# A change to a kernel

A Trainium2 kernel in raw Bass. Each change is traced through the code before it is run; then its result is given, and at the end why.

## The inputs

From the reference program:

~~~python
kernel_name = 'mk_decoder_postln_d2_seqx_r8_702ef8'
~~~

The reference program's inputs, by name, type and shape:

~~~text
x: float32 [16, 100, 128]
ctx_1024: float32 [16, 1444, 128]
_lenS2: int32 [16]
L0_attn_decay: float32 [128]
L0_attn_Wr: float32 [128, 128]
L0_attn_br: float32 [128]
L0_attn_Wg: float32 [128, 128]
L0_attn_bg: float32 [128]
L0_attn_Wo: float32 [128, 128]
L0_attn_bo: float32 [128]
L0_attn_ln_w: float32 [128]
L0_attn_ln_b: float32 [128]
L0_xattn_Wq: float32 [128, 1024]
L0_xattn_Wk: float32 [128, 1024]
L0_xattn_Wv: float32 [128, 1024]
L0_xattn_Wo: float32 [1024, 128]
L0_xattn_q_norm_w: float32 [64]
L0_xattn_k_norm_w: float32 [64]
L0_ffn_router_weight: float32 [8, 128]
L0_ffn_router_bias: float32 [8]
L0_ffn_gate_up_proj: float32 [8, 128, 512]
L0_ffn_gate_up_bias: float32 [8, 512]
L0_ffn_down_proj: float32 [8, 256, 128]
L0_ffn_down_bias: float32 [8, 128]
L1_attn_Wq: float32 [128, 128]
L1_attn_bq: float32 [128]
L1_attn_Wk: float32 [128, 128]
L1_attn_bk: float32 [128]
L1_attn_Wv: float32 [128, 128]
L1_attn_bv: float32 [128]
L1_attn_Wo: float32 [128, 128]
L1_attn_bo: float32 [128]
L1_xattn_Wq: float32 [16, 128, 8]
L1_xattn_bq: float32 [16, 8]
L1_xattn_Wk: float32 [16, 128, 8]
L1_xattn_bk: float32 [16, 8]
L1_xattn_Wv: float32 [16, 128, 8]
L1_xattn_bv: float32 [16, 8]
L1_xattn_Wo: float32 [128, 128]
L1_xattn_bo: float32 [128]
L1_ffn_gate_w: float32 [128, 8]
L1_ffn_gate_b: float32 [8]
L1_ffn_W1: float32 [8, 128, 512]
L1_ffn_b1: float32 [8, 512]
L1_ffn_W2: float32 [8, 512, 128]
L1_ffn_b2: float32 [8, 128]
~~~

## The kernel

This version passes the check below. Parts that the changes do not touch are left out, as marked.

~~~python
from contextlib import ExitStack
import concourse.bass as bass
from concourse import mybir
ALU = mybir.AluOpType
# ... lines 5 to 10 stand in the diff
T = B * L
S = 1444
CH = 12
SP_FULL = S // CH
SP_MAX = SP_FULL + 1
HEADS = 16
HD0 = 64
HD1 = 8
# ... lines 19 to 24 stand in the diff
def rows(c):
    return SP_MAX if c < S % CH else SP_FULL
def off(c):
    return SP_FULL * c + min(c, S % CH)
class Net:
    def __init__(self, nc):
        self.nc = nc
        self.ctx = ExitStack()
    def __enter__(self):
# ... lines 34 to 37 left out
    def sb(self, name, shape, dt=F32):
        return self.ctx.enter_context(self.nc.sbuf_tensor(name, shape, dt))
    def ps(self, name, n=1):
        return self.ctx.enter_context(self.nc.psum_tensor(name, [128, n, 512], F32))
    def sem(self, name):
        return self.ctx.enter_context(self.nc.semaphore(name))
def over_heads(col, n):
    p, m = col.shape
    return col.unsqueeze(2).to_broadcast([p, m, n])
def norm_tokens(nc, tag, k, x, xT=None, gain=None, shift=None, out=None):
    with Net(nc) as n:
# ... lines 49 to 56 left out
        block = n.ctx.enter_context(nc.Block())
        @block.vector
        def _(dve):
            for b in range(B):
                dve.bn_stats(stats[:, b, :], x[:, b, :]).then_inc(s_stat, 1)
            for b in range(B):
                dve.wait_ge(s_stat, 2 * B * c + b + 1)
                dve.bn_aggr(mv[:, b, :], stats[:, b, :]).then_inc(s_stat, 1)
            dve.wait_ge(s_sd, c + 1)
            dve.reciprocal(rstd[:, :], sd[:, :]).then_inc(s_rstd, 1)
            dve.wait_ge(s_rstd, c + 1)
            for b in range(B):
                dve.tensor_scalar(x[:, b, :], x[:, b, :], mv[:, b, 0:1], rstd[:, b:b + 1],
                                  ALU.subtract, ALU.mult).then_inc(s_norm, 1)
        @block.scalar
        def _(act):
            act.wait_ge(s_stat, 2 * B * (c + 1))
            act.activation(sd[:, :], mv[:, :, 1], ACT.Sqrt, bias=k["eps"][0:L, 0:1]).then_inc(s_sd, 1)
            if xT is not None:
                for g in range(4):
                    act.wait_ge(s_turn, 4 * c + g + 1)
                    src = turned[:, g, 0:4 * L]
                    dst = xT[:, 4 * g * L:4 * (g + 1) * L]
                    if gain is None:
                        act.activation(dst, src, ACT.Copy).then_inc(s_evac, 1)
                    else:
                        act.activation(dst, src, ACT.Identity, bias=shift, scale=gain).then_inc(s_evac, 1)
        if xT is not None:
            @block.tensor
            def _(pe):
                for b in range(B):
                    pe.wait_ge(s_norm, B * c + b + 1)
                    t = pe.transpose(turned[:, b // 4, (b % 4) * L:(b % 4 + 1) * L], x[:, b, :],
                                     k["ident"][0:L, 0:L])
                    if b % 4 == 3:
                        t.then_inc(s_turn, 1)
        if out is not None:
            @block.sync
            def _(sp):
                sp.wait_ge(s_norm, B * (c + 1))
                sp.dma_start(out, x[:, :, :]).then_inc(s_out, 16)
                sp.wait_ge(s_out, 16)
def load_weights(nc, a, k, pairs):
    with Net(nc) as n:
        s_load = n.sem("s_load")
        s_const = n.sem("s_const")
        block = n.ctx.enter_context(nc.Block())
        @block.sync
        def _(sp):
            for dst, src in pairs[0::2]:
                sp.dma_start(dst, src).then_inc(s_load, 16)
            sp.wait_ge(s_load, 16 * len(pairs))
        @block.scalar
        def _(act):
            for dst, src in pairs[1::2]:
                act.dma_start(dst, src).then_inc(s_load, 16)
        @block.vector
# ... lines 114 to 120 stand in the diff
        block = n.ctx.enter_context(nc.Block())
        @block.sync
        def _(sp):
            for dst, src in pairs:
                sp.dma_start(dst, src).then_inc(s_load, 16)
            sp.wait_ge(s_load, 16 * len(pairs))
def recurrence(nc, k, x_steps, hidden):
    with Net(nc) as n:
        forget = n.sb("forget", [D, 1])
# ... lines 130 to 145 left out
        block = n.ctx.enter_context(nc.Block())
# ... lines 147 to 162 left out
        def _(act):
            act.activation(forget[:, :], k["decay"][:, :], ACT.Sigmoid).then_inc(s_gate, 1)
            for g in range(4):
                act.wait_ge(s_z, g + 1)
                act.activation(z[:, g * TG:(g + 1) * TG, :].rearrange("p t b -> p (t b)"),
                               zp[:, g, 0:TG * B], ACT.Sigmoid, bias=k["bg"][:, 0:1]).then_inc(s_gate, 1)
        @block.vector
        def _(dve):
            dve.tensor_scalar(c[:, :, :], xs[:, :, :], k["br"][:, 0:1], None, ALU.subtract).then_inc(s_pre, 1)
            dve.wait_ge(s_gate, 1)
            dve.tensor_scalar(negkeep[:, :], forget[:, :], -1.0, None, ALU.add).then_inc(s_pre, 1)
            dve.wait_ge(s_gate, 5)
            dve.wait_ge(s_pre, 2)
            dve.tensor_scalar(z[:, :, :], z[:, :, :], negkeep[:, 0:1], None, ALU.mult).then_inc(s_pre, 1)
            dve.wait_ge(s_pre, 3)
            dve.scalar_tensor_tensor(out=c[:, :, :].rearrange("p t b -> p (t b)"),
                                     in0=z[:, :, :].rearrange("p t b -> p (t b)"), scalar=-1.0,
                                     in1=c[:, :, :].rearrange("p t b -> p (t b)"),
                                     op0=ALU.mult, op1=ALU.mult).then_inc(s_pre, 1)
# ... lines 182 to 185 left out
            def step(t, p):
                dve.wait_ge(s_h, t)
                dve.scalar_tensor_tensor(out=w[:, p, :], in0=hidden[:, bass.ds(t - 1, 1), :].rearrange("p t b -> p (t b)"),
                                         scalar=forget[:, 0:1],
                                         in1=c[:, bass.ds(t, 1), :].rearrange("p t b -> p (t b)"),
                                         op0=ALU.mult, op1=ALU.add).then_inc(s_w, 1)
                dve.wait_ge(s_pred, t)
                dve.tensor_tensor(m[:, p, :], pred[:, p, 0:B],
                                  z[:, bass.ds(t, 1), :].rearrange("p t b -> p (t b)"), ALU.mult).then_inc(s_m, 1)
                dve.wait_ge(s_m, t + 1)
                dve.wait_ge(s_w, t + 1)
                dve.tensor_tensor(hidden[:, bass.ds(t, 1), :].rearrange("p t b -> p (t b)"), w[:, p, :], m[:, p, :],
                                  ALU.add).then_inc(s_h, 1)
# ... lines 199 to 207 left out
        block = n.ctx.enter_context(nc.Block())
        @block.tensor
        def _(pe):
            for b in range(B):
                t = pe.transpose(turned[0:L, b // 4, (b % 4) * D:(b % 4 + 1) * D], hidden[:, :, b],
                                 k["ident"][:, :])
                if b % 4 == 3:
                    t.then_inc(s_turn, 1)
        @block.vector
        def _(dve):
            for g in range(4):
                dve.wait_ge(s_turn, g + 1)
                dve.tensor_copy(y[:, 4 * g:4 * g + 4, :].rearrange("l b d -> l (b d)"),
                                turned[0:L, g, :]).then_inc(s_evac, 1)
def project_add(nc, k, tag, inT, weight, bias_row, x):
    with Net(nc) as n:
# ... lines 224 to 227 left out
        block = n.ctx.enter_context(nc.Block())
        @block.tensor
        def _(pe):
            for b in range(B):
                t = pe.matmul(prod[0:L, b // 4, (b % 4) * D:(b % 4 + 1) * D], inT[:, b * L:(b + 1) * L],
                              weight, start=True, stop=True)
                if b % 4 == 3:
                    t.then_inc(s_prod, 1)
        @block.vector
        def _(dve):
            dve.tensor_tensor(x[:, :, :], x[:, :, :], bias_row.unsqueeze(1).to_broadcast([L, B, D]),
                              ALU.add).then_inc(s_bias, 1)
            dve.wait_ge(s_bias, c + 1)
            for g in range(4):
                dve.wait_ge(s_prod, 4 * c + g + 1)
                xg = x[:, 4 * g:4 * g + 4, :].rearrange("l b d -> l (b d)")
                dve.tensor_tensor(xg, xg, prod[0:L, g, :], ALU.add).then_inc(s_add, 1)
def fold_weights(nc, k, wkT, wvT, wo, wkq, wvo):
    with Net(nc) as n:
# ... lines 247 to 257 left out
        block = n.ctx.enter_context(nc.Block())
        @block.tensor
        def _(pe):
            for r in range(4):
                for h in range(4 * r, 4 * r + 4):
                    j, bank = h % 2, h % 2 + 2 * (r % 2)
                    if r >= 2 and h < 4 * r + 2:
                        pe.wait_ge(s_evac, 2 * (r - 2) + 1 + j)
                    t = pe.matmul(prod[:, bank, (h // 2 % 2) * D:(h // 2 % 2 + 1) * D],
                                  wvT[64 * j:64 * j + 64, h // 2, :], wo[64 * j:64 * j + 64, h // 2, :],
                                  start=True, stop=True)
                t.then_inc(s_wvo, 1)
        @block.vector
        def _(dve):
            dve.tensor_tensor(norm_w[:, :], k["qnw"][:, :], k["knw"][:, :], ALU.mult).then_inc(s_nw, 1)
            dve.wait_ge(s_nw, 1)
            dve.tensor_scalar(wkq[:, :, :], wkT[:, :, :], norm_w[:, 0:1], HD0 ** -0.5, ALU.mult,
                              ALU.mult).then_inc(s_wkq, 1)
            dve.tensor_tensor(norm_row[:, :], k["qnw_row"][0:SP_MAX, :], k["knw_row"][0:SP_MAX, :],
                              ALU.mult).then_inc(s_cap, 1)
            dve.wait_ge(s_cap, 1)
            dve.tensor_reduce(cap[:, :], norm_row[:, :], AX_X, ALU.max, apply_absolute_value=True).then_inc(s_cap, 1)
            dve.tensor_copy(len_f[:, :], k["lens"][:, :]).then_inc(s_cap, 1)
            dve.wait_ge(s_cap, 3)
            dve.tensor_scalar(cap[:, :], cap[:, :], HD0 ** 0.5, None, ALU.mult).then_inc(s_cap, 1)
            mask = k["mask_bias"]
            dve.tensor_tensor(mask[:, :, :], k["row_of"][:, :].unsqueeze(1).to_broadcast([SP_MAX, B, CH]),
                              over_heads(len_f[:, :], CH), ALU.is_ge).then_inc(s_mask, 1)
            dve.wait_ge(s_mask, 1)
            dve.wait_ge(s_cap, 4)
            dve.tensor_scalar(mask[:, :, :], mask[:, :, :], MASKED, cap[:, 0:1], ALU.mult,
                              ALU.subtract).then_inc(s_mask, 1)
# ... lines 290 to 295 left out
def cross_attention_0(nc, k, ctxT_d, ctxN_d, x, xT, wq, wk, wkq, wvo):
    NS = 2 * CH
    with Net(nc) as n:
# ... lines 299 to 304 left out
        bias = [n.sb(f"bias{u}", [SP_MAX, CH]) for u in range(2)]
# ... lines 306 to 312 left out
        qblk = n.sb("qblk", [D, HEADS // 2, 2, L])
# ... lines 314 to 317 left out
        rden = n.sb("rden", [D, HALF])
        onorm = n.sb("onorm", [D, HALF])
        ring = n.ps("ring", 4)
        pvb = n.ps("pvb", 2)
# ... lines 322 to 343 left out
        s_pv = n.sem("s_pv")
# ... lines 345 to 355 left out
        def unit(b, i):
            if isinstance(b, int) and b >= B - 1 and i > 0 or isinstance(b, int) and b >= B:
                return UNITS * B + (1 if b == B - 1 else 2)  - 1
            return UNITS * (b + 1) + i - 1
        def twice(b, i):
            return 3 if isinstance(b, int) and b == -1 and i == 8 else 1
        block = n.ctx.enter_context(nc.Block())
        @block.sync
        def _(sp):
            def load(b, u):
                sp.dma_start(ctxT[u][:, :], ctxT_d[bass.ds(b, 1), :, :].rearrange("b d s -> (b d) s"))\
                  .then_inc(s_ctx[u], 16)
                sp.dma_start(ctxN[u][0:SP_FULL, :, :].rearrange("p c d -> p (c d)"),
                             ctxN_d[bass.ds(b, 1), 0:SP_FULL * CH * D].rearrange("b (p n) -> (b p) n", p=SP_FULL))\
                  .then_inc(s_ctx[u], 16)
                sp.dma_start(ctxN[u][SP_FULL:SP_MAX, 0:S % CH, :].rearrange("p c d -> p (c d)"),
                             ctxN_d[bass.ds(b, 1), SP_FULL * CH * D:S * D]).then_inc(s_ctx[u], 16)
            load(0, 0)
            load(1, 1)
            with sp.Fori(0, (B - 2) // 2) as i:
                for u in range(2):
                    sp.wait_ge(s_pv, NS * (2 * i + u + 1))
                    load(2 * i + u + 2, u)
        def batches(eng, batch):
            batch(0, 0, 1, tail=False)
            with eng.Fori(0, (B - 2) // 2) as i:
                batch(2 * i + 1, 1, i + 2)
                batch(2 * i + 2, 0, i + 2)
            batch(B - 1, 1, 0, prep=False)
        @block.tensor
        def _(pe):
# ... lines 387 to 433 left out
            def score(b, u, s):
                half, c = s // CH, s % CH
# ... lines 436 to 453 left out
            def batch(b, u, nth, prep=True, tail=True):
# ... lines 455 to 488 left out
        def _(act):
# ... lines 490 to 503 left out
            def batch(b, u, nth, prep=True, tail=True):
                for s in range(NS):
# ... lines 506 to 510 left out
                    act.activation(p[s % 4][0:r, :], p[s % 4][0:r, :], ACT.Exp,
                                   bias=bias[u][0:r, c:c + 1]).then_inc(s_exp, 1)
# ... lines 513 to 524 left out
        def _(pool):
# ... lines 526 to 532 left out
            def batch(b, u, nth, prep=True, tail=True):
                for s in range(NS):
                    half, c = s // CH, s % CH
# ... lines 536 to 557 left out
        def _(dve):
# ... lines 559 to 576 left out
            def take_turned(b, i):
                dve.wait_ge(s_qunit, unit(b, i) + 1)
                src = qb[:, 0, 0:4 * L].rearrange("p (a l) -> p a l", a=4)
# ... lines 580 to 594 left out
            def scale_scores(b, u, s):
                half, c = s // CH, s % CH
# ... lines 597 to 629 left out
            def batch(b, u, nth, prep=True, tail=True):
# ... lines 631 to 688 left out
def route(nc, tag, k, x, xT, router, router_row, down_bias, share, pair_softmax):
    with Net(nc) as n:
# ... lines 691 to 693 left out
        m1, pick, m2, den, rden, gap, egap = [t(v, False) for v in ("m1", "pick", "m2", "den", "rden", "gap", "egap")]
# ... lines 695 to 706 left out
        block = n.ctx.enter_context(nc.Block())
# ... lines 708 to 726 left out
        def _(act):
            if pair_softmax:
                act.wait_ge(s_v, 9)
                act.activation(egap[:, :], gap[:, :], ACT.Exp).then_inc(s_ex, 1)
            else:
                act.wait_ge(s_v, 10)
                act.activation(ex[:, :, :], lg2[:, :, :], ACT.Exp).then_inc(s_ex, 1)
# ... lines 734 to 797 left out
def gated_experts(nc, k, x, xT, w_up, b_up, w_down, share):
    N = 4 * L
    with Net(nc) as n:
# ... lines 801 to 818 left out
        block = n.ctx.enter_context(nc.Block())
# ... lines 820 to 847 left out
        def _(act):
            def group(g):
                for u in range(U):
                    act.wait_ge(s_mm, U * g + u + 1)
                    if not (isinstance(g, int) and u < 2):
                        act.wait_ge(s_hid, U * g + u - 1)
                    act.activation(up[:, u % 2, :], hid_ps[:, 2 * (u % 2) + 1, 0:N], ACT.Identity,
                                   bias=b_up[:, u // 2, 2 + u % 2:3 + u % 2]).then_inc(s_up, 1)
                    act.wait_ge(s_gate, U * g + u + 1)
                    act.activation(sig[:, u % 2, :], gate[:, u % 2, :], ACT.Sigmoid, scale=1.702).then_inc(s_sig, 1)
            groups(act, group)
        @block.gpsimd
        def _(pool):
            def group(g):
                for u in range(U):
                    pool.wait_ge(s_sig, U * g + u + 1)
                    pool.tensor_tensor(glu[:, u % 2, :], gate[:, u % 2, :], sig[:, u % 2, :], ALU.mult).then_inc(s_glu, 1)
            groups(pool, group)
        @block.vector
        def _(dve):
            def group(g):
                def first(u):
# ... lines 870 to 872 left out
                    dve.tensor_scalar(gate[:, u % 2, :], hid_ps[:, 2 * (u % 2), 0:N],
                                      b_up[:, u // 2, u % 2:u % 2 + 1], 7.0, ALU.add, ALU.min).then_inc(s_gate, 1)
                    dve.wait_ge(s_up, U * g + u + 1)
                    dve.tensor_scalar(up[:, u % 2, :], up[:, u % 2, :], 7.0, -7.0, ALU.min, ALU.max).then_inc(s_clip, 1)
                def second(u):
# ... lines 878 to 882 left out
                    dve.scalar_tensor_tensor(out=hid[e % 2][:, u % 2, :], in0=up[:, u % 2, :], scalar=1.0,
                                             in1=glu[:, u % 2, :], op0=ALU.add, op1=ALU.mult).then_inc(s_hid, 1)
# ... lines 885 to 904 left out
def relu_experts(nc, k, x, xT, w_up, b_up, w_down, share):
    N = 4 * L
    with Net(nc) as n:
# ... lines 908 to 915 left out
        block = n.ctx.enter_context(nc.Block())
# ... lines 917 to 921 left out
        def _(pe):
            def group(g):
# ... lines 924 to 928 left out
                for e in range(E):
                    for j in range(4):
# ... lines 931 to 933 left out
                        pe.matmul(hid_ps[:, j, 0:N], w_up[:, e, j * D:(j + 1) * D],
                                  xT[:, bass.ds(g * N, N)], start=True, stop=True).then_inc(s_mm, 1)
# ... lines 936 to 940 left out
        def _(act):
            def group(g):
                for u in range(U):
                    e, j = u // 4, u % 4
                    act.wait_ge(s_mm, U * g + u + 1)
                    if not (isinstance(g, int) and e < 2):
                        act.wait_ge(s_down, E * g + e - 1)
                    act.activation(hid[e % 2][:, j, :], hid_ps[:, j, 0:N], ACT.Relu,
                                   bias=b_up[:, e, j:j + 1]).then_inc(s_hid, 1)
            groups(act, group)
# ... lines 951 to 964 left out
def linear_attention(nc, k, x, xT):
    W = D + 1
    WO = D + HEADS
    with Net(nc) as n:
        qlow = n.sb("la_qlow", [D, T])
        qT = n.sb("la_qT", [D, T])
        kf = n.sb("la_kf", [L, B, D])
        klow = n.sb("la_klow", [L, B, D])
# ... lines 973 to 991 left out
        s_one = n.sem("la_s_one")
        block = n.ctx.enter_context(nc.Block())
# ... lines 994 to 1026 left out
        def _(act):
            for g in range(4):
                act.wait_ge(s_qe, 2 * g + 2)
                act.activation(qlow[:, 4 * g * L:4 * (g + 1) * L], qlow[:, 4 * g * L:4 * (g + 1) * L],
                               ACT.Exp).then_inc(s_qx, 1)
            act.wait_ge(s_f, 1)
            act.activation(klow[:, :, :], klow[:, :, :], ACT.Exp).then_inc(s_kx, 1)
            for g in range(4):
                act.wait_ge(s_turn, g + 1)
                act.activation(xT[:, 4 * g * L:4 * (g + 1) * L], banks[:, g, 0:4 * L], ACT.Copy).then_inc(s_te, 1)
        @block.vector
        def _(dve):
            dve.memset(v1[:, :, D:W], 1.0).then_inc(s_one, 1)
# ... lines 1040 to 1046 left out
            for r in range(B // 2):
                dve.wait_ge(s_kvp, r + 1)
                bank = banks[0:L, 4 + r % 4, :].rearrange("l (b m) -> l b m", b=2)
                dve.tensor_tensor(kf[:, 2 * r:2 * r + 2, :], bank[:, :, 0:D],
                                  k["bk1_row"][:, :].unsqueeze(1).to_broadcast([L, 2, D]), ALU.add).then_inc(s_ke, 1)
                dve.tensor_tensor(v1[:, 2 * r:2 * r + 2, 0:D], bank[:, :, D:2 * D],
                                  k["bv1_row"][:, :].unsqueeze(1).to_broadcast([L, 2, D]), ALU.add).then_inc(s_ke, 1)
            dve.wait_ge(s_ke, B)
            dve.tensor_scalar(klow[:, :, :], kf[:, :, :], 0.0, None, ALU.min).then_inc(s_f, 1)
            for g in range(4):
                cols = slice(4 * g * L, 4 * (g + 1) * L)
                dve.wait_ge(s_qx, g + 1)
                dve.tensor_tensor(qT[:, cols], qT[:, cols], qlow[:, cols], ALU.add).then_inc(s_one, 1)
            dve.wait_ge(s_kx, 1)
            dve.scalar_tensor_tensor(out=kf[:, :, :].rearrange("l b d -> l (b d)"),
                                     in0=kf[:, :, :].rearrange("l b d -> l (b d)"), scalar=0.0,
                                     in1=klow[:, :, :].rearrange("l b d -> l (b d)"),
                                     op0=ALU.max, op1=ALU.add).then_inc(s_f, 1)
            for b in range(B):
# ... lines 1066 to 1068 left out
                dve.tensor_scalar(kv[:, b, D:WO], k["head_of"][:, :], m[:, D:W], None, ALU.mult).then_inc(s_kve, 1)
            for r in range(6):
                nb = min(3, B - 3 * r)
                dve.wait_ge(s_o, r + 1)
                src = banks[0:L, r, 0:nb * WO].rearrange("l (b m) -> l b m", b=nb)
                rows_ = slice(3 * r, 3 * r + nb)
                dve.tensor_scalar(nrm[:, rows_, :], src[:, :, D:WO], 1e-6, None, ALU.add).then_inc(s_one, 1)
                dve.wait_ge(s_one, 6 + 2 * r)
                dve.reciprocal(rnrm[:, rows_, :], nrm[:, rows_, :]).then_inc(s_one, 1)
                dve.wait_ge(s_one, 7 + 2 * r)
                for b in range(nb):
                    t = dve.tensor_tensor(o[:, 3 * r + b, :].rearrange("l (h d) -> l h d", h=HEADS),
                                          src[:, b, 0:D].rearrange("l (h d) -> l h d", h=HEADS),
                                          over_heads(rnrm[:, 3 * r + b, :], HD1), ALU.mult)
                t.then_inc(s_oe, 1)
def cross_attention_1(nc, k, ctxT_d, x, xT):
    NS = 2 * CH
    TILES = -(-HEADS * L // D)
# ... lines 1087 to 1105 stand in the diff
        denb = n.ps("c1_denb", 1)
        aux = n.ps("c1_aux", 2)
# ... lines 1108 to 1116 stand in the diff
        s_score = n.sem("c1_s_score")
        s_exp = n.sem("c1_s_exp")
        s_pv = n.sem("c1_s_pv")
        s_take = n.sem("c1_s_take")
# ... lines 1121 to 1126 stand in the diff
                return UNITS * B + b - (B - 1)
            return UNITS * (b + 1) + i
        def twice(b, i):
            return 2 if isinstance(b, int) and b <= 0 and i == TAIL - 1 else 1
        plan = {0: [0, 1], 1: [2, 3], 2: [4, 5], 3: [6], 4: [TAIL], 19: [TURN]}
        for s in range(5, 18):
            plan[s] = [MAXIMA + 3 * (s - 5) + j for j in range(3)]
        first_plan = [i for i in range(UNITS) if i != TAIL]
        block = n.ctx.enter_context(nc.Block())
        def batches(eng, batch):
            batch(0, 0, 1, tail=False)
            with eng.Fori(0, (B - 2) // 2) as i:
                batch(2 * i + 1, 1, i + 2)
                batch(2 * i + 2, 0, i + 2)
            batch(B - 1, 1, 0, prep=False)
        def planned(s, prep, tail):
            for i in plan.get(s, []):
                if tail if i == TAIL else prep:
                    yield i
        @block.sync
        def _(sp):
# ... lines 1148 to 1166 stand in the diff
            def do(b, u, i):
                before = unit(b, i)
                last = isinstance(b, int) and b >= B - 1
                if last:
                    pe.wait_ge(s_ufree, before)
                elif not (isinstance(b, int) and b == -1 and i < 2):
                    pe.wait_ge(s_ufree, before - 1)
                bank = i % 2
                if i < 3:
# ... lines 1176 to 1183 stand in the diff
                        t = pe.matmul(aux[0:rows(c), bank, a * D:(a + 1) * D], ctxT[u][:, off(c):off(c) + rows(c)],
                                      k["wv2"][:, :], start=True, stop=True)
                elif i == TAIL:
                    pe.wait_ge(s_cat, b)
                    t = pe.matmul(aux[0:L, bank, 0:D], cat[:, :], k["wo2T"][:, :], start=True, stop=True)
                elif i < TURN:
                    t_, part = (i - MAXIMA) // 3, (i - MAXIMA) % 3
                    lo, hi = THIRDS[part]
                    if i == MAXIMA:
                        pe.wait_ge(s_k16, b + 2)
                        pe.wait_ge(s_q16, b + 2)
                    m = min(D, HEADS * L - t_ * D)
                    t = pe.matmul(aux[0:m, bank, 0:hi - lo], q16[:, t_ * D:t_ * D + m], k16[:, lo:hi],
                                  start=True, stop=True)
                else:
                    pe.wait_ge(s_neg, b + 2)
                    t = pe.transpose(aux[0:TILES, bank, 0:D], negmx[:, :], k["ident"][:, :])
                t.then_inc(s_unit, twice(b, i))
            def score(b, u, s):
                half, c = s // CH, s % CH
# ... lines 1204 to 1220 stand in the diff
                r = rows(c)
                if c == 0 and not (isinstance(b, int) and b == 0):
                    pe.wait_ge(s_take, 2 * b + half - 1)
                pe.wait_ge(s_exp, NS * b + s + 1)
                st, sp_ = c == 0, c == CH - 1
                for a in range(2):
                    g = 2 * half + a
                    pe.matmul(pvb[32 * g:32 * g + 32, 0, 0:4 * L], v[u][0:r, c, 32 * g:32 * g + 32],
# ... lines 1229 to 1233 left out
                t.then_inc(s_pv, 1)
            def batch(b, u, nth, prep=True, tail=True):
                if prep:
                    pe.wait_ge(s_ctx[1 - u], 16 * nth)
                for s in range(NS):
                    score(b, u, s)
                    if s >= 1:
                        weigh(b, u, s - 1)
                    for i in planned(s, prep, tail):
                        do(b, 1 - u, i)
                weigh(b, u, NS - 1)
# ... lines 1245 to 1259 stand in the diff
                    act.wait_ge(s_score, NS * b + s + 1)
                    if not (isinstance(b, int) and b == 0 and s < 4):
# ... lines 1262 to 1271 stand in the diff
                last = isinstance(b, int) and b >= B - 1
                dve.wait_ge(s_unit, unit(b, i) + 1)
                bank = aux[:, i % 2, :]
# ... lines 1275 to 1294 stand in the diff
                elif i < TURN:
                    t_, part = (i - MAXIMA) // 3, (i - MAXIMA) % 3
                    lo, hi = THIRDS[part]
                    m = min(D, HEADS * L - t_ * D)
                    dve.tensor_reduce(mx[0:m, t_, part:part + 1], bank[0:m, 0:hi - lo], AX_X,
                                      ALU.max).then_inc(s_ufree, 1)
                    if i == TURN - 1:
                        dve.wait_ge(s_ufree, unit(b, i) + 1)
                        dve.tensor_reduce(negmx[:, :], mx[:, :, :], AX_X, ALU.max, negate=True).then_inc(s_neg, 1)
# ... lines 1304 to 1324 stand in the diff
                for s in range(NS):
                    if s == 13:
                        take_half(b, 0)
                    for i in planned(s, prep, tail):
# ... lines 1329 to 1338 stand in the diff
            take(B, 0, TAIL)
def decoder(nc, a, out, upto=99):
    with Net(nc) as n:
        def load(name, shape, src=None, dt=F32):
            t = n.sb(name, shape, dt)
            pairs.append((t[tuple(slice(None) for _ in shape)], a[name] if src is None else src))
            return t
        def row(name, m):
            return load(name, [L if m != HD0 else SP_MAX, m], a[name].partition_broadcast(L if m != HD0 else SP_MAX))
        pairs = []
        k = {}
        k["norms"] = k["projects"] = 0
# ... lines 1351 to 1357 stand in the diff
        k["ident"] = load("ident", [D, D])
        k["row_of"] = load("row_of", [SP_MAX, CH])
        k["lens"] = load("lens", [SP_MAX, B], a["lens"].partition_broadcast(SP_MAX), I32)
        for name in ("decay", "bg", "br", "ln_w", "ln_b", "qnw", "knw"):
            k[name] = load(name, [D, 1])
        for name in ("bq1", "bk2", "bq2", "bv2"):
            k[name] = load(name, [D, 1])
        for name in ("bk1_row", "bv1_row", "bo1_row", "bo2_row"):
            k[name] = row(name, D)
        k["rank_row"] = row("rank_row", E)
        k["head_of"] = load("head_of", [D, HEADS])
        k["same_head"] = load("same_head", [D, D])
        k["head_in_four"] = load("head_in_four", [D, 4])
# ... lines 1371 to 1376 stand in the diff
        for name in ("wgT", "wrT", "woT0"):
            k[name] = load(name, [D, D])
        xT = n.sb("xT", [D, T])
        wq0 = load("wq0", [D, HEADS * HD0])
        wk0 = load("wk0", [D, HEADS * HD0])
        wkq = n.sb("wkq", [D, HEADS // 2, D])
        wvo = n.sb("wvo", [D, HEADS, D])
        with Net(nc) as n2:
# ... lines 1385 to 1442 left out
def lay_out(v):
# ... lines 1444 to 1483 left out
    o |= {
        "wq1": v[p + "Wq"], "wkv1": np.concatenate([v[p + "Wk"], v[p + "Wv"]], axis=1), "wo1": v[p + "Wo"],
        "bq1": col(v[p + "bq"]), "bk1_row": row(v[p + "bk"]), "bv1_row": row(v[p + "bv"]),
        "bo1_row": row(v[p + "bo"]),
        "head_of": (head[:, None] == np.arange(HEADS)[None, :]).astype(np.float32),
        "same_head": (head[:, None] == head[None, :]).astype(np.float32),
        "head_in_four": (head[:, None] % 4 == np.arange(4)[None, :]).astype(np.float32),
    }
    p = "L1_xattn_"
    heads = lambda w: w.transpose(1, 0, 2).reshape(D, D)
    o |= {
# ... lines 1495 to 1500 stand in the diff
        "w_up1": v[p + "W1"].transpose(1, 0, 2), "b_up1": hidden(v[p + "b1"], 4),
        "w_down1": v[p + "W2"].reshape(E, 4, D, D).transpose(2, 0, 1, 3), "b_down1": v[p + "b2"],
    }
    return {n: np.ascontiguousarray(w) for n, w in o.items()}
def kernel(**inputs):
    import numpy as _np
    import concourse.bacc as _bacc
    from concourse import mybir as _mybir
# ... lines 1509 to 1518 left out
~~~

## The check

Each version is built for the chip and then run in the instruction-level simulator with its race detector on. The run must end, and the outputs must be finite and agree with the reference within bounds. A version can fail by a data race, a semaphore race, a deadlock, NaN or inf, wrong values, a read of memory that it has not written, or a refusal by the build. The simulator fills memory that was never written with NaN and refuses most reads of bytes that still belong to an earlier tile.

## Change 1, to the kernel above

~~~diff
--- before.py
+++ after.py
@@ -5,6 +5,7 @@
 ACT = mybir.ActivationFunctionType
 F32 = mybir.dt.float32
 BF16 = mybir.dt.bfloat16
+F32R = mybir.dt.float32r
 I32 = mybir.dt.int32
 AX_X = mybir.AxisListType.X
 B, L, D = 16, 100, 128
@@ -19,6 +20,7 @@
 E = 8
 I0 = 256
 F1 = 512
+STACK = 3 * 4 * HD1
 HALF = 8 * L
 EPS = 1e-5
 MASKED = -30000.0
@@ -114,7 +116,6 @@
         def _(dve):
             dve.memset(k["eps"][:, :], EPS).then_inc(s_const, 1)
             dve.memset(k["ones"][:, :], 1.0).then_inc(s_const, 1)
-            dve.memset(k["ones16"][:, :], 1.0).then_inc(s_const, 1)
 def load_stage(nc, tag, pairs):
     with Net(nc) as n:
         s_load = n.sem(f"{tag}_s_load")
@@ -1087,19 +1088,24 @@
     THIRDS = [(off(0), off(4)), (off(4), off(8)), (off(8), S)]
     with Net(nc) as n:
         ctxT = [n.sb(f"c1_ctxT{u}", [D, S]) for u in range(2)]
-        kT = [n.sb(f"c1_kT{u}", [D, S]) for u in range(2)]
+        khigh = n.sb("c1_khigh", [D, S], F32R)
+        klow = n.sb("c1_klow", [D, S], F32R)
+        kstack = [n.sb(f"c1_kstack{u}", [D, 4, S], F32R) for u in range(2)]
         k16 = n.sb("c1_k16", [D, S], BF16)
         v = [n.sb(f"c1_v{u}", [SP_MAX, CH, D]) for u in range(2)]
         qT = n.sb("c1_qT", [D, L])
-        qblk = [n.sb(f"c1_qblk{u}", [D, HEADS, L]) for u in range(2)]
+        qbias = n.sb("c1_qbias", [STACK, 4])
+        qall = n.sb("c1_qall", [STACK, 4, L])
+        qparts = n.sb("c1_qparts", [STACK, 4, L], F32R)
+        qstack = [n.sb(f"c1_qstack{u}", [STACK + 1, TILES * D], F32R) for u in range(2)]
         q16 = n.sb("c1_q16", [D, HEADS * L], BF16)
         mx = n.sb("c1_mx", [D, TILES, 3])
         negmx = n.sb("c1_negmx", [D, TILES])
-        neg16 = n.sb("c1_neg16", [TILES, D], BF16)
-        negrow = [n.sb(f"c1_negrow{u}", [1, TILES * D], BF16) for u in range(2)]
+        neg = n.sb("c1_neg", [TILES, D], F32R)
         p = [n.sb(f"c1_p{j}", [SP_MAX, HALF]) for j in range(4)]
-        osum = n.sb("c1_osum", [D, 4, L])
-        rden = n.sb("c1_rden", [D, 4, L])
+        own = n.sb("c1_own", [D, 4, L])
+        own_den = n.sb("c1_own_den", [D, 4, L])
+        rden = n.sb("c1_rden", [D, L])
         cat = n.sb("c1_cat", [D, L])
         ring = n.ps("c1_ring", 4)
         pvb = n.ps("c1_pvb", 1)
@@ -1108,9 +1114,12 @@
         s_ctx = [n.sem(f"c1_s_ctx{u}") for u in range(2)]
         s_unit = n.sem("c1_s_unit")
         s_ufree = n.sem("c1_s_ufree")
+        s_high = n.sem("c1_s_high")
         s_k16 = n.sem("c1_s_k16")
-        s_qT = n.sem("c1_s_qT")
-        s_qblk = n.sem("c1_s_qblk")
+        s_stack = n.sem("c1_s_stack")
+        s_qhigh = n.sem("c1_s_qhigh")
+        s_qlow = n.sem("c1_s_qlow")
+        s_qstack = n.sem("c1_s_qstack")
         s_q16 = n.sem("c1_s_q16")
         s_neg = n.sem("c1_s_neg")
         s_row = n.sem("c1_s_row")
@@ -1121,6 +1130,7 @@
         s_fin = n.sem("c1_s_fin")
         s_cat = n.sem("c1_s_cat")
         s_one = n.sem("c1_s_one")
+        s_ones = n.sem("c1_s_ones")
         UNITS, TAIL, MAXIMA, TURN = 48, 7, 8, 47
         def unit(b, i):
             if isinstance(b, int) and b >= B - 1:
@@ -1148,19 +1158,28 @@
             def load(b, u):
                 sp.dma_start(ctxT[u][:, :], ctxT_d[bass.ds(b, 1), :, :].rearrange("b d s -> (b d) s"))\
                   .then_inc(s_ctx[u], 16)
+            def stack_keys(b, u):
+                sp.wait_ge(s_ufree, unit(b - 1, 3))
+                for g in range(4):
+                    for part, src in enumerate((khigh, khigh, klow)):
+                        sp.dma_start(kstack[u][32 * part:32 * part + 32, g, :].bitcast(F32),
+                                     src[32 * g:32 * g + 32, :].bitcast(F32)).then_inc(s_stack, 16)
             def send_row(b, u):
                 sp.wait_ge(s_ufree, unit(b - 1, TURN) + 1)
-                sp.dma_start(negrow[u][:, :].rearrange("a (t p) -> a t p", t=TILES),
-                             neg16[:, :]).then_inc(s_row, 16)
+                sp.dma_start(qstack[u][STACK:STACK + 1, :].bitcast(F32).rearrange("a (t p) -> a t p", t=TILES),
+                             neg[:, :].bitcast(F32)).then_inc(s_row, 16)
             load(0, 0)
             load(1, 1)
+            stack_keys(0, 0)
             send_row(0, 0)
             with sp.Fori(0, (B - 2) // 2) as i:
                 for u in range(2):
                     b = 2 * i + u
                     sp.wait_ge(s_unit, unit(b - 1, TAIL))
                     load(b + 2, u)
+                    stack_keys(b + 1, 1 - u)
                     send_row(b + 1, 1 - u)
+            stack_keys(B - 1, 1)
             send_row(B - 1, 1)
         @block.tensor
         def _(pe):
@@ -1176,8 +1195,11 @@
                     lo, hi = THIRDS[i]
                     t = pe.matmul(aux[:, bank, 0:hi - lo], k["wk2"][:, :], ctxT[u][:, lo:hi], start=True, stop=True)
                 elif i == 3:
-                    t = pe.matmul(aux[:, bank, 0:L], k["wq2"][:, :], xT[:, bass.ds((b + 1) * L, L)],
+                    tokens = xT[:, bass.ds((b + 1) * L, L)]
+                    for g in range(4):
+                        pe.matmul(aux[0:STACK, bank, g * L:(g + 1) * L], k["wq2_thrice"][:, g, :], tokens,
                                   start=True, stop=True)
+                    t = pe.matmul(aux[:, bank, 4 * L:5 * L], k["wq2"][:, :], tokens, start=True, stop=True)
                 elif i < TAIL:
                     for a in range(4):
                         c = 4 * (i - 4) + a
@@ -1204,17 +1226,14 @@
                 r = rows(c)
                 if s == 0:
                     pe.wait_ge(s_row, 16 * (b + 1))
-                    pe.wait_ge(s_qblk, b + 1)
+                    pe.wait_ge(s_stack, 12 * 16 * (b + 1))
+                    pe.wait_ge(s_qstack, b + 1)
                 if not (isinstance(b, int) and b == 0 and s < 2):
                     pe.wait_ge(s_exp, NS * b + s - 1)
                 for a in range(2):
                     g = 2 * half + a
-                    dst = ring[0:r, 2 * (s % 2) + a, 0:4 * L]
-                    pe.matmul(dst, k["ones16"][0:1, 0:r], negrow[u][0:1, 4 * g * L:4 * (g + 1) * L],
-                              start=True, stop=False)
-                    t = pe.matmul(dst, kT[u][:, off(c):off(c) + r],
-                                  qblk[u][:, 4 * g:4 * g + 4, :].rearrange("p h l -> p (h l)"),
-                                  start=False, stop=True)
+                    t = pe.matmul(ring[0:r, 2 * (s % 2) + a, 0:4 * L], kstack[u][0:STACK + 1, g, off(c):off(c) + r],
+                                  qstack[u][:, 4 * g * L:4 * (g + 1) * L], start=True, stop=True)
                 t.then_inc(s_score, 1)
             def weigh(b, u, s):
                 half, c = s // CH, s % CH
@@ -1245,15 +1264,28 @@
             pe.wait_ge(s_ctx[0], 16)
             for i in first_plan:
                 do(-1, 0, i)
+            pe.wait_ge(s_ones, 2)
             batches(pe, batch)
             do(B, 0, TAIL)
         @block.scalar
         def _(act):
-            def narrow(j, u):
-                act.wait_ge(s_ufree, unit(j - 1, 3))
-                act.activation(k16[:, :], kT[u][:, :], ACT.Copy).then_inc(s_k16, 1)
-                act.wait_ge(s_qblk, j + 1)
-                act.activation(q16[:, :], qblk[u][:, :, :].rearrange("p h l -> p (h l)"), ACT.Copy).then_inc(s_q16, 1)
+            def keep_high(b, i):
+                if i == 0 and not (isinstance(b, int) and b == -1):
+                    act.wait_ge(s_stack, 12 * 16 * (b + 1))
+                    act.wait_ge(s_k16, b + 1)
+                lo, hi = THIRDS[i]
+                act.wait_ge(s_unit, unit(b, i) + 1)
+                act.activation(khigh[:, lo:hi], aux[:, i % 2, 0:hi - lo], ACT.Identity,
+                               bias=k["bk2"][:, 0:1]).then_inc(s_high, 1)
+            def keep_high_queries(b):
+                act.wait_ge(s_ufree, unit(b, 3) + 1)
+                if not (isinstance(b, int) and b == -1):
+                    act.wait_ge(s_qstack, b + 1)
+                act.activation(qparts[:, :, :], qall[:, :, :], ACT.Copy).then_inc(s_qhigh, 1)
+            def narrow(b):
+                act.wait_ge(s_ufree, unit(b, 3))
+                act.wait_ge(s_high, 3 * (b + 2))
+                act.activation(k16[:, :], khigh[:, :].bitcast(F32), ACT.Copy).then_inc(s_k16, 1)
             def batch(b, u, nth, prep=True, tail=True):
                 for s in range(NS):
                     r = rows(s % CH)
@@ -1262,10 +1294,43 @@
                         act.wait_ge(s_pv, NS * b + s - 3)
                     act.activation(p[s % 4][0:r, :].rearrange("p (a n) -> p a n", a=2),
                                    ring[0:r, 2 * (s % 2):2 * (s % 2) + 2, 0:4 * L], ACT.Exp).then_inc(s_exp, 1)
+                    if prep and s == 0:
+                        keep_high(b, 0)
+                    if prep and s == 1:
+                        keep_high(b, 1)
+                        keep_high(b, 2)
                     if prep and s == 2:
-                        narrow(b + 1, 1 - u)
-            narrow(0, 0)
+                        keep_high_queries(b)
+                        narrow(b)
+            for i in range(3):
+                keep_high(-1, i)
+            keep_high_queries(-1)
+            narrow(-1)
             batches(act, batch)
+        @block.gpsimd
+        def _(pool):
+            def stack_queries(b, u):
+                pool.wait_ge(s_ufree, unit(b, 3) + 1)
+                if not (isinstance(b, int) and b == -1):
+                    pool.wait_ge(s_neg, b + 1)
+                pool.tensor_tensor(q16[:, :].rearrange("p (h l) -> p h l", h=HEADS), over_heads(k["head_of"][:, :], L),
+                                   qT[:, :].unsqueeze(1).to_broadcast([D, HEADS, L]), ALU.mult).then_inc(s_q16, 1)
+                pool.wait_ge(s_qhigh, b + 2)
+                low = slice(32, 64)
+                pool.tensor_tensor(qparts[low, :, :], qall[low, :, :], qparts[low, :, :].bitcast(F32),
+                                   ALU.subtract).then_inc(s_qlow, 1)
+                pool.wait_ge(s_qlow, b + 2)
+                for g in range(4):
+                    t = pool.tensor_tensor(
+                        qstack[u][0:STACK, 4 * g * L:4 * (g + 1) * L].rearrange("p (h l) -> p h l", h=4),
+                        over_heads(k["head_in_four"][0:STACK, :], L),
+                        qparts[:, g, :].bitcast(F32).unsqueeze(1).to_broadcast([STACK, 4, L]), ALU.mult)
+                t.then_inc(s_qstack, 1)
+            def batch(b, u, nth, prep=True, tail=True):
+                if prep:
+                    stack_queries(b, 1 - u)
+            stack_queries(-1, 0)
+            batches(pool, batch)
         @block.vector
         def _(dve):
             def take(b, u, i):
@@ -1275,20 +1340,23 @@
                 j = b + 1
                 if i < 3:
                     lo, hi = THIRDS[i]
-                    dve.tensor_scalar(kT[u][:, lo:hi], bank[:, 0:hi - lo], k["bk2"][:, 0:1], None,
-                                      ALU.add).then_inc(s_ufree, 1)
+                    dve.wait_ge(s_high, 3 * j + i + 1)
+                    dve.scalar_tensor_tensor(out=klow[:, lo:hi], in0=bank[:, 0:hi - lo], scalar=k["bk2"][:, 0:1],
+                                             in1=khigh[:, lo:hi].bitcast(F32), op0=ALU.add,
+                                             op1=ALU.subtract).then_inc(s_ufree, 1)
                 elif i == 3:
-                    dve.tensor_scalar(qT[:, :], bank[:, 0:L], k["bq2"][:, 0:1], HD1 ** -0.5, ALU.add,
-                                      ALU.mult).then_inc(s_ufree, 1)
-                    dve.wait_ge(s_ufree, unit(b, i) + 1)
-                    dve.tensor_tensor(qblk[u][:, :, :], over_heads(k["head_of"][:, :], L),
-                                      qT[:, :].unsqueeze(1).to_broadcast([D, HEADS, L]), ALU.mult).then_inc(s_qblk, 1)
+                    if not (isinstance(b, int) and b == -1):
+                        dve.wait_ge(s_q16, j)
+                        dve.wait_ge(s_qlow, j)
+                    dve.tensor_scalar(qT[:, :], bank[:, 4 * L:5 * L], k["bq2"][:, 0:1], HD1 ** -0.5, ALU.add, ALU.mult)
+                    dve.scalar_tensor_tensor(out=qall[:, :, :], in0=bank[0:STACK, 0:4 * L].rearrange("p (g l) -> p g l", g=4),
+                                             scalar=HD1 ** -0.5, in1=over_heads(qbias[:, :], L), op0=ALU.mult,
+                                             op1=ALU.add).then_inc(s_ufree, 1)
                 elif i < TAIL:
-                    for full, lo, hi in ((True, 0, 4),):
-                        c = 4 * (i - 4)
-                        r = rows(c)
-                        dve.tensor_copy(v[u][0:r, c:c + 4, :].rearrange("p c d -> p (c d)"), bank[0:r, :])\
-                           .then_inc(s_ufree, twice(b, i))
+                    c = 4 * (i - 4)
+                    r = rows(c)
+                    dve.tensor_copy(v[u][0:r, c:c + 4, :].rearrange("p c d -> p (c d)"), bank[0:r, :])\
+                       .then_inc(s_ufree, twice(b, i))
                 elif i == TAIL:
                     xb = x[:, bass.ds(b - 1, 1), :].rearrange("l b d -> l (b d)")
                     dve.tensor_tensor(xb, xb, bank[0:L, 0:D], ALU.add).then_inc(s_ufree, 1)
@@ -1304,21 +1372,23 @@
                 else:
                     if not (isinstance(b, int) and b == -1):
                         dve.wait_ge(s_row, 16 * j)
-                    dve.tensor_copy(neg16[:, :], bank[0:TILES, 0:D]).then_inc(s_ufree, 1)
+                    dve.tensor_copy(neg[:, :], bank[0:TILES, 0:D]).then_inc(s_ufree, 1)
             def take_half(b, half):
                 lo = 64 * half
-                dve.wait_ge(s_pv, NS * b + CH * (half + 1))
-                dve.tensor_copy(osum[lo:lo + 64, :, :].rearrange("p j l -> p (j l)"), pvb[lo:lo + 64, 0, 0:4 * L])
-                dve.reciprocal(rden[lo:lo + 64, :, :].rearrange("p j l -> p (j l)"),
-                               denb[64 - lo:128 - lo, 0, 0:4 * L]).then_inc(s_take, 1)
+                for dst, src, at in ((own, pvb, lo), (own_den, denb, 64 - lo)):
+                    dve.wait_ge(s_pv, NS * b + CH * (half + 1))
+                    t = dve.tensor_tensor(dst[lo:lo + 64, :, :],
+                                          src[at:at + 64, 0, 0:4 * L].rearrange("p (j l) -> p j l", j=4),
+                                          over_heads(k["head_in_four"][at:at + 64, :], L), ALU.mult)
+                t.then_inc(s_take, 1)
             def finish(b):
                 dve.wait_ge(s_take, 2 * b + 2)
-                dve.tensor_tensor(osum[:, :, :], osum[:, :, :], rden[:, :, :], ALU.mult).then_inc(s_fin, 1)
+                dve.tensor_reduce(rden[:, :], own_den[:, :, :].rearrange("p j l -> p l j"), AX_X, ALU.add).then_inc(s_fin, 1)
+                dve.tensor_reduce(cat[:, :], own[:, :, :].rearrange("p j l -> p l j"), AX_X, ALU.add)
                 dve.wait_ge(s_fin, 3 * b + 1)
-                dve.tensor_tensor(osum[:, :, :], osum[:, :, :], over_heads(k["head_in_four"][:, :], L),
-                                  ALU.mult).then_inc(s_fin, 1)
+                dve.reciprocal(rden[:, :], rden[:, :]).then_inc(s_fin, 1)
                 dve.wait_ge(s_fin, 3 * b + 2)
-                dve.tensor_reduce(cat[:, :], osum[:, :, :].rearrange("p j l -> p l j"), AX_X, ALU.add).then_inc(s_fin, 1)
+                dve.tensor_tensor(cat[:, :], cat[:, :], rden[:, :], ALU.mult).then_inc(s_fin, 1)
                 dve.wait_ge(s_fin, 3 * b + 3)
                 dve.tensor_scalar(cat[:, :], cat[:, :], k["bv2"][:, 0:1], None, ALU.add).then_inc(s_cat, 1)
             def batch(b, u, nth, prep=True, tail=True):
@@ -1329,10 +1399,13 @@
                         take(b, 1 - u, i)
                 take_half(b, 1)
                 finish(b)
+            for u in range(2):
+                dve.memset(kstack[u][STACK:STACK + 1, :, :], 1.0).then_inc(s_ones, 1)
+            dve.tensor_scalar(qbias[:, :], k["bq2_thrice"][:, :], HD1 ** -0.5, None, ALU.mult).then_inc(s_one, 1)
             dve.memset(mx[:, :, :], 0.0).then_inc(s_one, 1)
             dve.tensor_tensor(x[:, :, :], x[:, :, :], k["bo2_row"][:, :].unsqueeze(1).to_broadcast([L, B, D]),
                               ALU.add).then_inc(s_one, 1)
-            dve.wait_ge(s_one, 2)
+            dve.wait_ge(s_one, 3)
             for i in first_plan:
                 take(-1, 0, i)
             batches(dve, batch)
@@ -1351,7 +1424,6 @@
         k["norm_sems"] = [n.sem(f"s_{v}") for v in ("stats", "sd", "rstd", "normed", "turned", "evacuated", "out")]
         k["project_sems"] = [n.sem(f"s_{v}") for v in ("product", "bias", "sum")]
         k["ones"] = n.sb("ones", [D, D])
-        k["ones16"] = n.sb("ones16", [1, D], BF16)
         k["eps"] = n.sb("eps", [D, 1])
         k["mask_bias"] = n.sb("mask_bias", [SP_MAX, B, CH])
         x = load("x", [L, B, D])
@@ -1371,6 +1443,8 @@
         k["wkv1"] = load("wkv1", [D, 2 * D])
         for name in ("wq1", "wo1", "wq2", "wk2", "wv2", "wo2T"):
             k[name] = load(name, [D, D])
+        k["wq2_thrice"] = load("wq2_thrice", [D, 4, STACK])
+        k["bq2_thrice"] = load("bq2_thrice", [STACK, 4])
         k["qnw_row"] = row("qnw_row", HD0)
         k["knw_row"] = row("knw_row", HD0)
         k["bo0_row"] = row("bo0_row", D)
@@ -1495,6 +1569,8 @@
         "wq2": heads(v[p + "Wq"]), "wk2": heads(v[p + "Wk"]), "wv2": heads(v[p + "Wv"]), "wo2T": v[p + "Wo"].T,
         "bq2": col(v[p + "bq"]), "bk2": col(v[p + "bk"]), "bv2": col(v[p + "bv"]), "bo2_row": row(v[p + "bo"]),
     }
+    thrice = lambda w: np.stack([np.tile(w[:, 32 * g:32 * g + 32], 3) for g in range(4)], axis=1)
+    o |= {"wq2_thrice": thrice(o["wq2"]), "bq2_thrice": thrice(o["bq2"].T)[0].T}
     p = "L1_ffn_"
     o |= {
         "router1": v[p + "gate_w"], "router_row1": row(v[p + "gate_b"]),
~~~

### Trace

1. Hunks in order.
 - `F32R`, and `STACK = 3*4*8 = 96`.
 - `ones16` is dropped, both its memset and its allocation.
 - Buffers: `kT`, `qblk`, `neg16`, `negrow` and `osum` go. `khigh`, `klow`, `kstack[2]`, `qbias`, `qall`, `qparts`, `qstack[2]`, `neg`, `own` and `own_den` come, and `rden` shrinks.
 - Semaphores: `s_high`, `s_stack`, `s_qhigh`, `s_qlow`, `s_qstack` and `s_ones` come. `s_qT` and `s_qblk` go.
 - SP: `stack_keys`, 12 DMAs per batch; `send_row` now writes row 96 of `qstack`.
 - PE: unit 3 becomes five matmuls; a score becomes one fp32r matmul with K=97.
 - ACT: `keep_high`, `keep_high_queries`, `narrow`. Pool: `stack_queries`.
 - DVE: `take`, `take_half`, `finish` and the start.
 - Inputs: `wq2_thrice`, `bq2_thrice`.

2. Space per partition. TILES = ceil(1600/128) = 13.
 - Removed: kT 2×5776 = 11552, qblk 2×6400 = 12800, neg16 256, negrow 2×3328 = 6656, osum 1600, rden 1600, ones16 256. Sum 34720.
 - Added: khigh and klow 11552, kstack 2×23104 = 46208, qbias 16, qall 1600, qparts 1600, qstack 2×6656 = 13312, neg 512, own 1600, own_den 1600, rden 400, wq2_thrice 4×96×4 = 1536, bq2_thrice 16. Sum 79952.
 - Growth is about 45.2 KB.
 - Totals inside the attention: ctxT 11552, khigh/klow 11552, kstack 46208, k16 2888, v 2×12×512 = 12288, qT 400, the q buffers 16528, q16 3200, mx 156, negmx 52, neg 512, p 4×3200 = 12800, own/own_den/rden/cat 4000. About 122136.
 - Decoder level, as printed: x 8192, xT 6400, ident 512, ones 512, mask_bias 768, head_of and the like about 700, same_head 512, wgT/wrT/woT0 1536, wkv1 1024, six D×D 3072, rows about 3000, wq2_thrice 1536. About 28 KB.
 - wq0 and wk0 are 4096 each, wkq 4096 and wvo 8192, about 20.5 KB more. That gives about 171 KB.
 - The expert weights sit in lines left out. If resident at fp32, `w_up1` [D, E, 512] would be 16384 and `w_down1` [D, E, 4, D] another 16384, giving about 204 KB against about 208 KiB. Layer 0's would add 16384 + 8192. Which of them live at that moment is not printed, so the total cannot be formed.

3. SP, first trip. `stack_keys(0,0)` waits s_ufree ≥ unit(-1,3) = 48·0+3 = 3, so klow thirds 0..2 are written. Each take waited `s_high`, so khigh is complete too. Destination partitions are 0, 32 and 64, sources 32g. Both are legal ranges of 32, and row 0..31 × 1444 fp32 is one run per partition. s_stack reaches 192, and PE waits `12*16*(b+1)` = 192 at b=0. Can another batch's DMA fill it? The next `stack_keys(1,1)` waits unit(0,3) = 51. Unit 0 of batch 0 is planned at s=0, after `score(0,0,0)`, which waited 192; its takes follow. So s_stack is full before that, and no mixing is possible.

4. Is kstack[u] free for reuse? `stack_keys(2,0)` waits s_ufree ≥ unit(1,3). Unit 0 of batch 1 is issued by PE after score(1,1,0). All score(0,...) matmuls reading kstack[0] completed earlier in PE order, and PE completes matmuls in order. Closed. For qstack, Pool `stack_queries(b,·)` writes qstack[1-u], last read by the scores of b-1; it waits unit(b,3)+1 of s_ufree, later than score(b,·,2). Closed.

5. klow overwritten by batch b's take i<3 while `stack_keys(b)` still reads it? take waits `s_high` ≥ 3j+i+1. ACT `keep_high(b,0)` waits `s_stack ≥ 192(b+1)`, so those DMAs had landed. `keep_high(b,0)` also waits `s_k16 ≥ b+1`, its own earlier reader. Closed.

6. Deadlock on the ACT order? ACT at s=0 does exp(b,0), then keep_high(b,0) waits s_unit for unit 0, issued by PE after score(b,0). At s=1, keep_high 1 and 2 wait units 1 and 2. PE does unit 1 in plan[0], but unit 2 is in plan[1], after score(b,1) and weigh(b,0). score(b,1) needs exp(NS·b-1+1): done. weigh(b,0) needs exp(b,0): done. Unit 2 waits s_ufree ≥ before-1, i.e. unit 0 taken. DVE takes unit 0 after s_high. Unit 3 at s=1 needs unit 1 taken. At s=2, exp needs score(b,2), which waits s_exp through (b,0). keep_high_queries waits s_ufree unit(b,3)+1; DVE takes unit 3 without ACT. No cycle.

7. Does unit 3 at batch b≥0 add waits from DVE that cycle? `dve.wait_ge(s_q16, j)` and `s_qlow, j` with j=b+1 ask for the previous Pool set, counts 1 per call: after stack_queries(-1) both are 1, j=1 for b=0. Pool's first call waits only ufree 4, s_qhigh 1 and, on its own subtract, s_qlow 1, so it completes. qall is read by ACT for `s_qhigh` and by Pool for `s_qlow`; s_qlow follows s_qhigh, so the DVE overwrite is ordered. qT is read for q16: ordered.

8. qT is written by a `tensor_scalar` with no increment, followed by the qall op with `s_ufree`. Pool reads qT after s_ufree unit(b,3)+1. Does the second op's increment cover the first? The Vector queue is strict FIFO, and the next op does not start until the pipe empties. `take_half` used the same shape before: an unmarked copy, then a marked reciprocal, with `finish` reading both. Here the two read one bank, aux bank 1, and both are DVE. Closed by FIFO.

9. PSUM of unit 3: bank 1 (i%2), five slices of 100 columns = 500 ≤ 512. The first four write partitions 0..95, the last 0..127, columns disjoint, each `start=True, stop=True`. Clearing bits does not clear data, and nothing accumulates. Only the last increments s_unit; PE completes in order. Closed.

10. fp32r operands. kstack is written by DMA bitcast to F32 on both sides, so no cast is involved. khigh is an F32R output of ACT, klow an F32R output of DVE, so both come rounded. `kstack` row 96 is a memset of an F32R tile with 1.0, `[96:97, :, :]`, start partition 96, legal. qstack is written by Pool with an F32R output; head_in_four is 0/1 and the product exact. `send_row` copies `neg`, F32R from tensor_copy. The matmul has K=97 with both operands F32R, and moving N=400 is within 512. The stationary M is 120 or 121. Whether fp32r wants an even column count the Trainium skill does not say.

11. Precision. The stack holds keys [high, high, low] against query parts. `wq2_thrice[:, g, :]` is three copies of 32 columns. qparts part 0 is rounded q, part 1 (partitions 32..63) q - round(q), part 2 rounded q. The product is kh·qh + kh·ql + kl·qh. The bias: `thrice(o["bq2"].T)` takes a [1,128] to [1,4,96], `[0].T` gives [96,4]. Correct. `wq2` is [128,128], so thrice is [128,4,96]. Correct. `head[:,None]%4` on rows 0..95: row p has head (p//8)%4, the head within each group of 32. Correct, provided channel 32g+r belongs to head 4g+r//8. Column order h = 4g+h' matches q16's.

12. The max row. negmx is over k16·q16 for the shift only. `neg` is rounded to F32R; the same shift applies to numerator and denominator, so any error cancels. mx rows beyond 64 in the last tile are 0 by memset. neg[t,p] goes to column 128t+p of row 96, which is h·L+l. HEADS·L = 1600 < 1664. Only columns below 1600 are read. Closed.

13. Pool's q16 overwrite: it waits `s_neg ≥ b+1`, so the maxima of the previous call were reduced, and PE had finished reading. PE reads after `s_q16, b+2`. k16: ACT `narrow(b)` writes after ufree unit(b,3) for this batch; PE's earlier maxima reads precede unit 0 of this batch. Closed. qparts overwritten by ACT waits `s_qstack b+1`: Pool read it. Pool instructions between cores: partitions match (32..63, then 0..95 same partitions), and waits exist.

14. `s_row`: send_row(b+1) writes qstack row 96 of the other slot after unit(b,TURN)+1. That slot's readers, the scores of b-1, are done. Pool writes only 0..95. `neg` overwrite waits `s_row`. Closed.

15. take_half: halves at lo=0 read pvb 0..63 and denb 64..127, with head_in_four[64:128] for the latter. Is that the right mask? Denominators of group g sit 64 away, so partition 64+p stands for p, and head(64+p)%4 = head(p)%4. Correct. SBUF input starts at 64, PSUM at 64, output at 0: one SBUF tensor input, legal. `own_den` masked sum over j yields the one denominator. finish: s_fin counts 3 per batch: reduce 1, reciprocal 2, multiply 3, matching waits 3b+1..3b+3. cat's unmarked reduce lies between the s_fin+1 reduce and the reciprocal; the multiply waits 3b+2, the reciprocal coming later in the FIFO. Does finish overwrite `cat` while PE still reads the prior TAIL? Take TAIL of b waits s_unit for it at s=4, before finish(b). Closed. own overwritten by the next half: the reduce that reads it precedes the reciprocal, and DVE's wait 3b+2 on that reciprocal's increment comes before the overwrite.

16. `s_ones` 2 is waited by PE before the batches. `s_one` 3: qbias, mx, x; DVE waits 3. DVE reads khigh as bitcast. In take i<3, in0 is PSUM and in1 SBUF: legal. ACT and DVE both read aux bank i%2, keep_high first, DVE after s_high, so bank access by the two is ordered. But ACT keep_high(i+1) reads the other bank while DVE reads bank i: different banks. Unit i+2 waits for take i. Closed.

17. Does `load(b+2,u)` on SP still hold? ctxT[u] is read only by preparation of b; SP waits unit(b-1,TAIL) = 7 on s_unit at b=0. first_plan gives unit 6 a double step through `twice`, so the count 7 is reached only after unit 6. Then `stack_keys(1,1)` waits ufree 51 with PE progress independent of SP: `pe.wait_ge(s_ctx[1-u])` was for load(1,1), issued. Load for b=2 precedes stack_keys(1,1). No cycle. The last `stack_keys(15,1)` waits unit(14,3), b an int: 48·15+3. Closed.

18. Weighing. Every count, slot and mask closes. The riskiest new access is the K=97 fp32r matmul reading `kstack`, closed by `pe.wait_ge(s_stack, 12 * 16 * (b + 1))` and `s_ones`. What stays open is SBUF space (the weights held meanwhile are in omitted lines) and fp32r rules. The forecast is a pass, with a build refusal as the main alternative.

Verdict before the run: it passes the check (chance of passing: 66 in 100).

### Result

The version was refused by the build.

~~~text
AssertionError: memset: ap has dtype dt.float32r, which MEMSET cannot write (the compiler back end fails NEFF generation with NCC_IXCG864, an ISA check); memset a float32 bitcast of the access pattern instead, ap.bitcast(dt.float32), which fills it with the constant's float32 bits (a float32r matmul truncates the low 12 mantissa bits of whatever the tile holds)
  line 1592, in kernel: decoder(nc, args, out)
  line 1500, in decoder: cross_attention_1(nc, k, a["ctxT"], x, xT)
  line 1334, in cross_attention_1: @block.vector
  line 1403, in _: dve.memset(kstack[u][STACK:STACK + 1, :, :], 1.0).then_inc(s_ones, 1)
~~~

## Trying a fix

The build refuses the vector block's `dve.memset(kstack[u][STACK:STACK + 1, :, :], 1.0)` at line 1403: `kstack` is allocated by the change with dtype `F32R`, and the message says MEMSET cannot write dt.float32r. Step 10 of the trace looked at this very memset and checked only its start partition, 96, not whether the instruction may write the dtype. The change set it off by replacing the old `ones16` row with a row of ones inside the float32r stack. A repair has to write 1.0 into row 96 of both stacks through a float32 view. The bits are the same, and 1.0 has no low mantissa bits to lose in truncation. Retyping `kstack` would disturb the matmul operands, so the view belongs at the memset. The other printed memsets of the change, such as that of `mx`, write F32 tiles, and the DMAs into `kstack` and `qstack` already bitcast both sides.

~~~diff
--- before.py
+++ after.py
@@ -1401,5 +1401,5 @@
                 finish(b)
             for u in range(2):
-                dve.memset(kstack[u][STACK:STACK + 1, :, :], 1.0).then_inc(s_ones, 1)
+                dve.memset(kstack[u][STACK:STACK + 1, :, :].bitcast(F32), 1.0).then_inc(s_ones, 1)
             dve.tensor_scalar(qbias[:, :], k["bq2_thrice"][:, :], HD1 ** -0.5, None, ALU.mult).then_inc(s_one, 1)
             dve.memset(mx[:, :, :], 0.0).then_inc(s_one, 1)
~~~

The memset now writes a float32 view of the same row, so MEMSET meets a dtype that it can write, and `s_ones` still reaches 2. No space or count changes. The refusal came before most of the vector section was built, so a second fault may follow: the float32r matmul with K=97 reads rows moved by DMA as float32, `klow` is not rounded by its DMA, and the unmarked vector writes of `qT` and `cat` rest on queue order. A pass is somewhat more likely than not. Chance of passing: 62 in 100.

The patched version failed with a data race.

~~~text
RaceCondition: Serialization hazard (Pool instruction with Q7 core 2 reading SBUF partitions 32-47 then Pool instruction with Q7 core 0 reading SBUF partitions 32-47): the earlier instruction is Pool instruction #454 and engine Pool is only synchronized with Pool instructions through #453 when the current instruction issues; two Q7 cores both reading, or both writing, the same 16 SBUF partitions at the same time can corrupt data and hang the Pool engine (seen on trn2 hardware). Make the Pool engine wait for the earlier instruction's completion before it issues the current one.
Earlier instruction:
I-8817 :  PL TensorTensor wait:S[c1_s_ufree]>=4 out=[dt.bfloat16@c1_q16_set:[[1600, 128], [1, 1600]]] in=[dt.float32@head_of_set:[[16, 128], [1, 16], [0, 100]], dt.float32@c1_qT_set:[[100, 128], [0, 16], [1, 100]]] op=AluOpType.mult  update:S[c1_s_q16]++1
Current instruction:
[cut]
~~~

### A second try, on top of the first

The run shows that the first fault is gone: the build accepts the bitcast memset, and a race that the refusal hid now shows. In `stack_queries` the product into `q16` reads from partition 0, so core 2 reads partitions 32-47. The next Pool instruction, on `low = slice(32, 64)`, starts at partition 32, so core 0 reads 32-47. The earlier one is #454, with `wait:S[c1_s_ufree]>=4` and `update:S[c1_s_q16]++1`. The current one is cut but likely this subtract. Its wait on `s_qhigh` counts an increment by the scalar engine and does not cover the Pool's own #454. Step 13 of the trace judged partitions alone, not the cores. A repair has to wait for the count b + 2 of `s_q16` before the subtract. After it, `s_qlow` already guards the return to partition 0, and the later products keep one mapping.

~~~diff
--- before.py
+++ after.py
@@ -1317,4 +1317,5 @@
                                    qT[:, :].unsqueeze(1).to_broadcast([D, HEADS, L]), ALU.mult).then_inc(s_q16, 1)
                 pool.wait_ge(s_qhigh, b + 2)
+                pool.wait_ge(s_q16, b + 2)
                 low = slice(32, 64)
                 pool.tensor_tensor(qparts[low, :, :], qall[low, :, :], qparts[low, :, :].bitcast(F32),
~~~

Each call raises `s_q16` once, from b = -1 on, so b + 2 is exactly this call's increment; it precedes the wait on the same engine and adds no cycle. The prior call's stack products are covered too, since `s_qhigh` follows `s_qstack`. No space changes. What remains open are races later in the batch loop and the numbers of the float32r scores, which no run has reached yet. Chance of passing: 73 in 100.

The patched version passed the check.

The pass confirms that MEMSET takes the float32 view and that `pool.wait_ge(s_q16, b + 2)` orders the two Pool reads. The patch cures both faults and gives up only the overlap of the subtraction with the `q16` product. The first try's "other printed memsets of the change, such as that of `mx`" is false: that memset was there before, and the change adds only the `kstack` one. The patched version was not run on a chip.

## Why change 1 failed

The rule for the first fault comes from the build's message: MEMSET cannot write float32r. Before the change the row of ones was `ones16`, a BF16 tile, and its memset was legal. The cast changes the type that MEMSET sees, not the bytes or the value, so row 96 of `kstack` still adds the shift in row 96 of `qstack` to each score, scaled by exactly one.

The runs showed a second fault. In a Pool compute instruction the Q7 cores are counted from the start partition of the operand. The Trainium skill's GPSIMD page states the basis: program order is no barrier between the cores. Before the change this attention had no Pool program, so nothing there could meet the hazard.

On a chip. The build refuses this version, so no program exists and nothing reaches a chip.

The trace in hindsight. Step 10 called the memset of `kstack` row 96 legal after checking only its start partition. The code hinted at the question: each DMA that touches `kstack` or row 96 of `qstack` goes through `.bitcast(F32)`, and this memset, the only other writer of `kstack`, had none. Step 18 left "fp32r rules" open in general, without naming this instruction.

Step 4 placed Pool's write of `qstack` "later than score(b,·,2)". The ground it gave, the wait on `s_ufree`, does not show that: unit 3 stands in `plan[1]`, so that wait by itself only puts the write after `score(b, u, 1)`. It is `pool.wait_ge(s_qhigh, b + 2)` that puts the write after `score(b, u, 2)`, since `keep_high_queries(b)` follows the exponential of s = 2. The slot is free with either wait, because its readers are the scores of b-1.

Step 8 closed by FIFO, but it also named the pipeline emptying between two Vector operations. The Trainium skill's VectorE page warns that the DRAIN is a start-to-start gap, not a data-visibility fence, so the emptying by itself does not prove that the unmarked `qT` write is covered.

Step 13 wrote "partitions match" and "waits exist". Partitions 32 to 63 belong to cores 0 and 1 in the `low` subtraction, and to cores 2 and 3 in the `q16` product before it and the `qstack` products after it. `pool.wait_ge(s_qlow, b + 2)` orders the later pair. The earlier pair had no wait until the patched version added one.

To carry over. When a change turns a buffer into float32r, list each instruction that writes it and check that the opcode may write that dtype. A memset needs a float32 bitcast of the access pattern.
